# A change to a kernel

A Trainium2 kernel in raw Bass for eight cores. Each change is traced through the code before it is run; then its result is given, and at the end why.

## The inputs

From the reference program:

~~~python
kernel_name = 'mk_seq_postln_d1_jaxref_1024_58aef8'
def setup_inputs(seed: int = 0):
    np.random.seed(seed)
    _w = jnp.asarray
    def _L0_attn_setup():
        import jax, jax.numpy as jnp
        import numpy as np
        B, S, D, H = (2, 2048, 1024, 16)
        HD = D // H
        def _rope_cos_sin(seq_len, head_dim, base=10000.0):
            i = jnp.arange(head_dim // 2, dtype=jnp.float32)
            theta = base ** (-2.0 * i / head_dim)
            m = jnp.arange(seq_len, dtype=jnp.float32)
            ang = jnp.outer(m, theta)
            return (jnp.cos(ang), jnp.sin(ang))
        def _apply_rope(x, cos, sin):
            xr = x[..., 0::2]
            xi = x[..., 1::2]
            c = cos[None, :, None, :]
            s = sin[None, :, None, :]
            out_r = xr * c - xi * s
            out_i = xr * s + xi * c
            return jnp.stack([out_r, out_i], axis=-1).reshape(x.shape)
        key = jax.random.key(seed)
        ks = jax.random.split(key, 7)
        sc = 1.0 / np.sqrt(D)
        return {'x': jax.random.normal(ks[0], (B, S, D), dtype=jnp.float32), 'wq_w': jax.random.normal(ks[1], (D, D), dtype=jnp.float32) * sc, 'wq_b': jax.random.normal(ks[2], (D,), dtype=jnp.float32) * 0.01, 'wk_w': jax.random.normal(ks[3], (D, D), dtype=jnp.float32) * sc, 'wk_b': jax.random.normal(ks[4], (D,), dtype=jnp.float32) * 0.01, 'wv_w': jax.random.normal(ks[5], (D, D), dtype=jnp.float32) * sc, 'wv_b': jax.random.normal(ks[6], (D,), dtype=jnp.float32) * 0.01}
    _L0_attn_in = _L0_attn_setup()
    def _L0_ffn_setup():
        import jax, jax.numpy as jnp
        import numpy as np
        FP8_MAX = 448.0
        SCALE = 1.0
        _FP8_DTYPE = getattr(jnp, 'float8_e4m3fn', jnp.float16)
        def quantize_e4m3(t, scale):
            return jnp.clip(t / scale, -FP8_MAX, FP8_MAX).astype(_FP8_DTYPE)
        key = jax.random.key(seed)
        kx, kw = jax.random.split(key)
        B, N, C, F = (8, 4096, 1024, 1024)
        x = jax.random.normal(kx, (B, N, C), dtype=jnp.float32)
        weight = jax.random.normal(kw, (F, C), dtype=jnp.float32) * 0.02
        bias = jnp.zeros((F,), dtype=jnp.float32)
        return {'x': x, 'weight': weight, 'bias': bias}
    _L0_ffn_in = _L0_ffn_setup()
    _d = {
        "L0_attn_x": _L0_attn_in["x"],
        "L0_attn_wq_w": _L0_attn_in["wq_w"],
        "L0_attn_wq_b": _L0_attn_in["wq_b"],
        "L0_attn_wk_w": _L0_attn_in["wk_w"],
        "L0_attn_wk_b": _L0_attn_in["wk_b"],
        "L0_attn_wv_w": _L0_attn_in["wv_w"],
        "L0_attn_wv_b": _L0_attn_in["wv_b"],
        "L0_ffn_weight": _L0_ffn_in["weight"],
        "L0_ffn_bias": _L0_ffn_in["bias"],
    }
    _x0 = _d["L0_attn_x"]
    _d["L0_attn_x"] = jax.random.normal(jax.random.fold_in(jax.random.key(seed), 1), (8, 2048, 1024), dtype=_x0.dtype)
    del _x0
    return _d
~~~

## The kernel

This version passes the check below.

~~~python
import numpy as np
import ml_dtypes
import concourse.bass as bass
import concourse.mybir as mybir
from concourse.bass_utils import run_bass_kernel_spmd
from contextlib import ExitStack
F32 = mybir.dt.float32
BF16 = mybir.dt.bfloat16
F8 = mybir.dt.float8e4
AF = mybir.ActivationFunctionType
ALU = mybir.AluOpType
B, S, D, H, HD = 8, 2048, 1024, 16, 64
NT = S // 128
NC = D // 128
NP = H // 2
SHIFT = -8.0
EPS = 1e-5
SWAP = [k ^ 1 for k in range(32)]
NB = 32
NSTEP = NB * NT
SPLIT = 28
def block_of(b):
    if b < 16:
        return b // 8, (b % 8) // 2, b % 2
    if b < SPLIT:
        return 2 + b % 4 // 2, (b - 16) // 4, b % 2
    return 2 + b % 2, 3, (b - SPLIT) // 2
def q_block(p, c):
    return 8 * (p // 2) + 2 * c + p % 2 if p < 4 else 16 + 4 * c + p - 4
JOBS = []
JIDX = {}
FILL = {}
JEND = {}
MMS = {"K": 8, "Q": 8, "V": 16, "T": 4, "F": 8}
def place(job, n0, n1):
    j = len(JOBS)
    JOBS.append(job)
    JIDX[job] = j
    total = MMS[job[0]]
    lo = 0
    for n in range(n0, n1):
        hi = total * (n - n0 + 1) // (n1 - n0)
        if hi > lo:
            FILL.setdefault(n, []).append((j, lo, hi))
            lo = hi
    JEND[j] = n1 - 1
def place_run(jobs, n0, n1):
    ticks = 8 * len(jobs)
    t = 0
    for n in range(n0, n1):
        end = ticks * (n - n0 + 1) // (n1 - n0)
        while t < end:
            job, lo = jobs[t // 8], t % 8
            hi = min(8, lo + end - t)
            w = MMS[job[0]] // 8
            if lo == 0:
                JIDX[job] = len(JOBS)
                JOBS.append(job)
            j = JIDX[job]
            FILL.setdefault(n, []).append((j, lo * w, hi * w))
            t += hi - lo
            if hi == 8:
                JEND[j] = n
place(("K", 0, 0), -1, 0)
place(("Q", 0, 0), -1, 0)
for _n, _jobs in ((0, [("V", 0, 0), ("V", 0, 1)]), (1, [("K", 1, 0)]),
                  (2, [("Q", 1, 0), ("K", 0, 1)]), (3, [("V", 0, 2), ("V", 0, 3)]), (4, [("K", 1, 1)]),
                  (5, [("Q", 0, 1)]), (6, [("K", 0, 2)]), (7, [("V", 0, 4), ("V", 0, 5)]), (8, [("K", 1, 2)]),
                  (9, [("Q", 1, 1)]), (10, [("K", 0, 3)]), (11, [("V", 0, 6), ("V", 0, 7)]), (12, [("K", 1, 3)])):
    for _job in _jobs:
        place(_job, _n, _n + 1)
FIRST = len(JOBS)
_run = [("Q", _p, _c) for _c in (2, 3) for _p in (0, 1)]
for _g in (1, 2):
    _run += [("K", 2 * _g, _c) for _c in range(4)] + [("Q", 2 * _g, 0)] + [("V", _g, _i) for _i in range(8)]
    _run += [("K", 2 * _g + 1, _c) for _c in range(4)] + [("Q", 2 * _g + 1, 0)]
    if _g == 1:
        _run += [("Q", _p, _c) for _c in range(1, 4) for _p in (2, 3)]
place_run(_run, 13, 256)
_run = [("K", 6, _c) for _c in range(4)] + [("Q", 6, 0)] + [("V", 3, _i) for _i in range(8)]
_run += [("K", 7, _c) for _c in range(4)] + [("Q", 7, 0)]
place_run(_run, 256, 300)
place_run([("Q", _p, 1) for _p in range(4, 8)], 300, 322)
GROUPS = []
BN1, YQ, Y1, BN2, OUT, RS1, RS2 = {}, {}, {}, {}, {}, {}, {}
def at(table, n, what):
    table.setdefault(n, []).append(what)
def layernorm1(tiles, bn, rs, yq, y):
    GROUPS.append(tuple(tiles))
    at(RS1, rs, len(GROUPS) - 1)
    for k, t in enumerate(tiles):
        at(BN1, bn[k], t)
        at(YQ, yq[k], t)
        at(Y1, y[k], t)
def transpose(t, n):
    place(("T", t, 0), n, n + 1)
    place(("T", t, 1), n, n + 1)
def second(t, bn, rs, out):
    at(BN2, bn, t)
    at(RS2, rs, t)
    at(OUT, out, t)
layernorm1((0, 1), (322, 324), 327, (328, 329), (332, 336))
layernorm1((2, 3), (334, 339), 343, (345, 350), (347, 352))
layernorm1((4, 5), (386, 390), 393, (394, 400), (397, 404))
layernorm1((6, 7), (405, 409), 412, (414, 420), (416, 422))
layernorm1((8, 9), (450, 453), 456, (457, 461), (459, 463))
layernorm1((10, 11), (465, 469), 472, (473, 478), (475, 480))
layernorm1((12, 13), (483, 486), 489, (491, 496), (493, 498))
def tile(t, n, a, b):
    for half in range(2):
        place(("T", t + 1, half), n, n + a)
        place(("F", t, half), n + a, n + a + b)
        n += a + b
place(("Q", 4, 2), 323, 327)
place(("Q", 5, 2), 327, 331)
place(("T", 0, 0), 332, 334)
place(("T", 0, 1), 334, 336)
tile(0, 336, 2, 4)
tile(1, 348, 2, 4)
place(("Q", 6, 2), 360, 364)
tile(2, 364, 2, 4)
place(("Q", 7, 2), 376, 380)
place(("F", 3, 0), 380, 384)
place(("F", 3, 1), 385, 389)
place(("Q", 4, 3), 389, 394)
place(("Q", 5, 3), 394, 399)
place(("T", 4, 0), 399, 401)
place(("T", 4, 1), 401, 403)
tile(4, 403, 3, 4)
tile(5, 417, 3, 4)
place(("Q", 6, 3), 431, 435)
tile(6, 435, 3, 4)
place(("Q", 7, 3), 449, 454)
place(("F", 7, 0), 454, 458)
place(("F", 7, 1), 459, 463)
place(("T", 8, 0), 463, 465)
place(("T", 8, 1), 465, 467)
tile(8, 467, 2, 3)
tile(9, 477, 2, 3)
tile(10, 487, 1, 3)
tile(11, 496, 1, 3)
tile(12, 504, 1, 3)
place(("F", 13, 0), 514, 515)
place(("F", 13, 1), 515, 516)
for _t in range(12):
    _n = JEND[JIDX["F", _t, 1]]
    second(_t, _n + 1, _n + 4, _n + 6)
second(12, 512, 513, 517)
second(13, 518, 518, 519)
TAIL = 14
layernorm1((14, 15), (514, 514), 515, (516, 516), (518, 518))
for _t in (14, 15):
    transpose(_t, 518)
for _k, _t in enumerate((14, 15)):
    for _c2 in range(2):
        place(("F", _t, _c2), 519 + _k, 520 + _k)
    second(_t, 519 + _k, 519 + _k, 520 + _k)
NEND = 527
EVAC = {}
for _j in range(len(JOBS)):
    at(EVAC, JEND[_j], _j)
GROUP_OF = {t: gi for gi, ts in enumerate(GROUPS) for t in ts}
def on_act(j):
    kind = JOBS[j][0]
    return (j < FIRST and kind in "KQ") or (kind == "T" and JOBS[j][2] == 1)
def in_scores(j):
    return JOBS[j][0] == "T" and JOBS[j][1] >= TAIL
BANK, BEFORE = {}, {}
_turn = [j for j in range(len(JOBS)) if not in_scores(j)]
for _k, _j in enumerate(_turn):
    BANK[_j] = _k % 2
    BEFORE[_j] = _turn[_k - 2] if _k >= 2 else None
DVE_EVACS = np.cumsum([0 if on_act(j) else 1 for j in range(len(JOBS))]).tolist()
ACT_EVACS = np.cumsum([1 if on_act(j) else 0 for j in range(len(JOBS))]).tolist()
UNITS = [j for j, job in enumerate(JOBS) if job[0] in "KQ"]
UNIT = {JOBS[j]: u for u, j in enumerate(UNITS)}
PV_AT = {}
for _n in range(NSTEP + 2):
    _b, _kt = _n // NT, _n % NT
    if _b == 0 or _kt < 2 or _kt > 4 or _n >= NSTEP:
        PV_AT[_n] = [_n - 2] if _n >= 2 else []
    else:
        PV_AT[_n] = {2: [], 3: [_n - 3], 4: [_n - 3, _n - 2]}[_kt]
NORM_AT = {16 * (b + 1) + 1: b for b in range(NB)}
NRM_READ, NRM_DONE = [], []
for _b in range(NB):
    _base = NRM_DONE[-1] if _b else 0
    NRM_READ.append(_base + (3 if _b >= SPLIT else 2))
    NRM_DONE.append(NRM_READ[-1] + 1)
NQ = 16
QUANT_AT = {68 + 16 * (q // 2) + 6 * (q % 2): q for q in range(NQ)}
def needs(t):
    return 19 + 4 * (t // 4) if t < 12 else 29 + 2 * ((t - 12) // 2)
def build_nc():
    nc = bass.Bass("TRN2", target_bir_lowering=False)
    def hin(name, shape, dt=F32):
        return nc.dram_tensor(name, list(shape), dt, kind="ExternalInput").ap()
    x_h = hin("x", (4, 128, 4, D))
    xt_h = hin("xTc", (4, 128, NC, 512))
    wq_h = hin("wqg", (NP, 128, NC, 128))
    wk_h = hin("wkg", (NP, 128, NC, 128))
    wv_h = hin("wvg", (4, 128, NC, 256))
    wf_h = hin("wfh", (NQ, 128, 512))
    bq_h = hin("bq", (128, 8))
    bk_h = hin("bk", (128, 8))
    bv_h = hin("bvrep", (128, D))
    bf_h = hin("bfrep", (128, D))
    tab_h = hin("tab", (128, 4, 2, 512), BF16)
    eyb_h = hin("eyebf", (128, 128), BF16)
    out_h = nc.dram_tensor("out", [S, D], F32, kind="ExternalOutput").ap()
    base = 16512
    top = [base]
    def sb(name, shape, dt=F32, offset=None):
        size = int(np.prod(shape[1:])) * {F32: 4, BF16: 2, F8: 1}[dt]
        if offset is None:
            offset = top[0]
            top[0] += (size + 31) // 32 * 32
        return nc.alloc_sbuf_tensor_at(name, list(shape), dt, offset=offset)
    eyebf = sb("eyebf_s", (128, 128), BF16)
    eye8 = sb("eye8", (128, 128), F8)
    bq_s = sb("bq_s", (128, 8))
    bk_s = sb("bk_s", (128, 8))
    rc_s = sb("rc_s", (128, 8))
    bn = sb("bn", (128, 8, 12))
    mv = sb("mv", (128, 8, 2))
    lnv = sb("lnv", (128, 8))
    rstd = sb("rstd", (128, 8))
    xr = sb("xr", (128, NT, D))
    xT_at = top[0]
    xT = sb("xT", (128, 4, NC, 512), BF16)
    kT = sb("kT", (128, 2, 2, S), BF16)
    qT = sb("qT", (128, 8, 512), BF16)
    va = sb("va", (128, 2, NT, 260), BF16)
    tab = sb("tab_s", (128, 4, 2, 512), BF16)
    PT = sb("PT", (128, 4, 1024), BF16)
    wk = sb("wk", (128, 2, NC, 128), BF16)
    wq = sb("wq", (128, 4, NC, 128), BF16)
    wv = sb("wv", (128, NC, 256), BF16)
    wfq = sb("wfq", (128, NC, D), BF16)
    bv_s = sb("bv_s", (128, D))
    wst_at = top[0]
    wst = sb("wst", (128, 2, 512))
    w16 = sb("w16", (128, 512))
    w8 = sb("w8", (128, 3, 512), F8)
    wd = sb("wd", (128, 512), BF16)
    on_s = sb("on_s", (128, 512))
    raw = sb("raw", (128, 2, 512), BF16)
    t1 = sb("t1", (128, 512), BF16)
    t2 = sb("t2", (128, 512), BF16)
    t3 = sb("t3", (128, 512), BF16)
    assert top[0] <= 229344, top[0]
    zf = sb("zf", (128, 4, D), offset=xT_at)
    yqT = sb("yqT", (128, 2, NC, 128), BF16, offset=wst_at)
    yq8 = sb("yq8", (128, 2, D), F8, offset=wst_at + 4096)
    with ExitStack() as ctx:
        ps_sc = ctx.enter_context(nc.psum_tensor("ps_sc", [128, 2, 1024], F32))
        ps_pv = ctx.enter_context(nc.psum_tensor("ps_pv", [128, 2, 512], F32))
        ps_j = ctx.enter_context(nc.psum_tensor("ps_j", [128, 2, 512], F32))
        def sem(name):
            return ctx.enter_context(nc.semaphore(name))
        y_bias = sem("y_bias")
        ld_bias, ld_eye, ld_wv, ld_bvr = map(sem, ("ld_bias", "ld_eye", "ld_wv", "ld_bvr"))
        ld_bv0 = sem("ld_bv0")
        ld_tab = [sem("ld_tab%d" % c) for c in range(4)]
        ld_wk = [sem("ld_wk%d" % c) for c in range(2)]
        ld_wq = [sem("ld_wq%d" % c) for c in range(4)]
        ld_x0 = [sem("ld_x0_%d" % k) for k in range(2)]
        ld_x = [sem("ld_x%d" % c) for c in range(4)]
        ld_xr = [sem("ld_xr%d" % c) for c in range(4)]
        ld_wf = [sem("ld_wf%d" % c) for c in range(2)]
        ones_ok, eye8_ok, warm_ok = map(sem, ("ones_ok", "eye8_ok", "warm_ok"))
        job_mm, dve_out, act_out = map(sem, ("job_mm", "dve_out", "act_out"))
        rope = sem("rope")
        sc_done, exp_done, pv_done, nrm = map(sem, ("sc_done", "exp_done", "pv_done", "nrm"))
        wq_dve = sem("wq_dve")
        bn1, rs1, y_ok, yq_ok = map(sem, ("bn1", "rs1", "y_ok", "yq_ok"))
        bn2, rs2, o_ok = map(sem, ("bn2", "rs2", "o_ok"))
        st_out = [sem("st_out%d" % c) for c in range(4)]
        block = ctx.enter_context(nc.Block())
        def bank_of(j):
            if in_scores(j):
                _, t, half = JOBS[j]
                return ps_sc.ap()[:, t - TAIL, half * 512:half * 512 + 512]
            return ps_j.ap()[:, BANK[j], :]
        def evicted(e, j):
            if on_act(j):
                e.wait_ge(act_out, ACT_EVACS[j])
            else:
                e.wait_ge(dve_out, DVE_EVACS[j])
        def bank_free(e, j):
            if in_scores(j):
                e.wait_ge(exp_done, NSTEP)
            elif BEFORE[j] is not None:
                evicted(e, BEFORE[j])
        @block.sync
        def _(e):
            e.dma_start(out=bk_s[:], in_=bk_h).then_inc(ld_bias, 16)
            e.dma_start(out=bq_s[:], in_=bq_h).then_inc(ld_bias, 16)
            e.wait_ge(ld_wk[0], 16)
            e.dma_start(out=tab[:, 0], in_=tab_h[:, 0]).then_inc(ld_tab[0], 16)
            e.wait_ge(ld_wq[0], 16)
            e.dma_start(out=bv_s[:, 0:256], in_=bv_h[:, 0:256]).then_inc(ld_bv0, 16)
            e.wait_ge(ld_wq[1], 16)
            e.dma_start(out=tab[:, 1], in_=tab_h[:, 1]).then_inc(ld_tab[1], 16)
            e.wait_ge(ld_x[1], 16)
            e.dma_start(out=tab[:, 2], in_=tab_h[:, 2]).then_inc(ld_tab[2], 16)
            e.wait_ge(ld_x[2], 16)
            e.dma_start(out=tab[:, 3], in_=tab_h[:, 3]).then_inc(ld_tab[3], 16)
            e.wait_ge(ld_x[3], 16)
            e.dma_start(out=bv_s[:, 256:1024], in_=bv_h[:, 256:1024]).then_inc(ld_bvr, 16)
            e.dma_start(out=eyebf[:], in_=eyb_h).then_inc(ld_eye, 16)
            def load_wf(q):
                if q >= 2:
                    e.wait_ge(wq_dve, 6 * (q - 2) + 4)
                e.dma_start(out=wst[:, q % 2, :], in_=wf_h[q]).then_inc(ld_wf[q % 2], 16)
            e.wait_ge(sc_done, 40)
            load_wf(0)
            load_wf(1)
            for q in range(2, NQ):
                load_wf(q)
            for i in range(NT):
                e.wait_ge(o_ok, i + 1)
                e.dma_start(out=out_h[i * 128:(i + 1) * 128, :], in_=zf[:, i % 4, :]).then_inc(st_out[i % 4], 16)
            for c in range(4):
                e.wait_ge(st_out[c], 64)
        @block.gpsimd
        def _(e):
            e.dma_start(out=wk[:, 0], in_=wk_h[0]).then_inc(ld_wk[0], 16)
            for k in range(2):
                e.dma_start(out=xT[:, 0, 4 * k:4 * k + 4], in_=xt_h[0, :, 4 * k:4 * k + 4]).then_inc(ld_x0[k], 16)
            e.dma_start(out=wq[:, 0], in_=wq_h[0]).then_inc(ld_wq[0], 16)
            e.dma_start(out=wv[:], in_=wv_h[0]).then_inc(ld_wv, 16)
            e.dma_start(out=wk[:, 1], in_=wk_h[1]).then_inc(ld_wk[1], 16)
            e.dma_start(out=wq[:, 1], in_=wq_h[1]).then_inc(ld_wq[1], 16)
            e.memset(va.ap().rearrange("p b t (h d) -> p (b t h) d", d=65)[:, :, 64:65], 1.0).then_inc(ones_ok, 1)
            for c in range(1, 4):
                e.dma_start(out=xT[:, c], in_=xt_h[c]).then_inc(ld_x[c], 16)
            for c in range(4):
                e.dma_start(out=xr[:, 4 * c:4 * c + 4, :], in_=x_h[c]).then_inc(ld_xr[c], 16)
            def load_k(p):
                e.wait_ge(job_mm, JIDX["K", p - 2, 3] + 1)
                e.dma_start(out=wk[:, p % 2], in_=wk_h[p]).then_inc(ld_wk[p % 2], 16)
            def load_q(p):
                if p >= 4:
                    e.wait_ge(job_mm, JIDX["Q", p - 4, 3] + 1)
                e.dma_start(out=wq[:, p % 4], in_=wq_h[p]).then_inc(ld_wq[p % 4], 16)
            for g in range(1, 4):
                load_k(2 * g)
                e.wait_ge(job_mm, JIDX["V", g - 1, 7] + 1)
                e.dma_start(out=wv[:], in_=wv_h[g]).then_inc(ld_wv, 16)
                load_k(2 * g + 1)
                load_q(2 * g)
                load_q(2 * g + 1)
            for i in range(NT):
                e.wait_ge(y_ok, i + 1)
                if i:
                    e.wait_ge(y_bias, 16 * i)
                e.dma_start(out=xr[:, i, :], in_=bf_h, accum_op=ALU.add).then_inc(y_bias, 16)
        @block.tensor
        def _(e):
            e.wait_ge(ones_ok, 1)
            def job_part(j, lo, hi):
                job = JOBS[j]
                kind, total = job[0], MMS[job[0]]
                ps = bank_of(j)
                if lo == 0:
                    bank_free(e, j)
                if kind in "KQ":
                    _, p, c = job
                    w = wk[:, p % 2] if kind == "K" else wq[:, p % 4]
                    if lo == 0:
                        if kind == "K":
                            e.wait_ge(ld_wk[p % 2], 16 * (p // 2 + 1))
                        else:
                            e.wait_ge(ld_wq[p % 4], 16 * (p // 4 + 1))
                        if c:
                            e.wait_ge(ld_x[c], 16)
                    for cc in range(lo, hi):
                        if j == 0 and cc % 4 == 0:
                            e.wait_ge(ld_x0[cc // 4], 16)
                        i = e.matmul(ps, w[:, cc, :], xT[:, c, cc, :],
                                     start=(cc == 0), stop=(cc == NC - 1))
                elif kind == "V":
                    _, g, v = job
                    if lo == 0:
                        e.wait_ge(ld_wv, 16 * (g + 1))
                        if v >= 2:
                            e.wait_ge(ld_x[v // 2], 16)
                    for m in range(lo, hi):
                        st, cc = 2 * v + m // 8, m % 8
                        i = e.matmul(ps[:, (m // 8) * 256:(m // 8 + 1) * 256],
                                     xT[:, st // 4, cc, (st % 4) * 128:(st % 4 + 1) * 128], wv[:, cc, :],
                                     start=(m == 0), stop=(m == 15), skip_group_check=True)
                elif kind == "T":
                    _, t, half = job
                    if lo == 0:
                        e.wait_ge(yq_ok, t + 1)
                        e.wait_ge(eye8_ok, 1)
                    for m in range(lo, hi):
                        ct = 4 * half + m
                        i = e.matmul(ps[:, m * 128:(m + 1) * 128], yq8[:, t % 2, ct * 128:(ct + 1) * 128],
                                     eye8[:], start=True, stop=True)
                else:
                    _, t, c2 = job
                    if lo == 0:
                        evicted(e, JIDX["T", t, 0])
                        evicted(e, JIDX["T", t, 1])
                        e.wait_ge(wq_dve, 6 * NQ)
                    for cc in range(lo, hi):
                        i = e.matmul(ps, yqT[:, t % 2, cc, :], wfq[:, cc, c2 * 512:(c2 + 1) * 512],
                                     start=(cc == 0), stop=(cc == NC - 1))
                if hi == total:
                    i.then_inc(job_mm, 1)
            def scores(n):
                b, kt = n // NT, n % NT
                g, qc, hp = block_of(b)
                if n >= 2:
                    e.wait_ge(exp_done, n - 1)
                if b < SPLIT:
                    if kt == 0:
                        e.wait_ge(rope, 4 * (UNIT["Q", 2 * g + hp, qc] + 1))
                    if kt % 4 == 0 and qc == 0:
                        e.wait_ge(rope, 4 * (UNIT["K", 2 * g + hp, kt // 4] + 1))
                    for half in range(2):
                        r0 = half * 64
                        i = e.matmul(ps_sc[:, n % 2, half * 512:(half + 1) * 512],
                                     kT[r0:r0 + 64, g % 2, hp, kt * 128:(kt + 1) * 128],
                                     qT[r0:r0 + 64, q_block(2 * g + hp, qc) % 8, :],
                                     start=True, stop=True, tile_position=(r0, 0))
                else:
                    q0 = 256 * hp
                    if kt == 0:
                        e.wait_ge(rope, 4 * (UNIT["Q", 2 * g, qc] + 1))
                        e.wait_ge(rope, 4 * (UNIT["Q", 2 * g + 1, qc] + 1))
                    for m in range(4):
                        pr, half = m // 2, m % 2
                        r0 = half * 64
                        i = e.matmul(ps_sc[:, n % 2, half * 512 + pr * 256:half * 512 + pr * 256 + 256],
                                     kT[r0:r0 + 64, g % 2, pr, kt * 128:(kt + 1) * 128],
                                     qT[r0:r0 + 64, q_block(2 * g + pr, qc) % 8, q0:q0 + 256],
                                     start=True, stop=True, tile_position=(r0, 0))
                i.then_inc(sc_done, 1)
            def pv(n):
                b, kt = n // NT, n % NT
                g, qc, hp = block_of(b)
                e.wait_ge(exp_done, n + 1)
                if kt == 0 and b:
                    e.wait_ge(nrm, NRM_READ[b - 1])
                if kt % 2 == 0 and b in (0, 8, 16, 18):
                    evicted(e, JIDX["V", g, kt // 2])
                for half in range(2):
                    for t in range(4):
                        h = 2 * (hp if b < SPLIT else t // 2) + half
                        i = e.matmul(ps_pv[:, half, t * 65:t * 65 + 65],
                                     PT[:, n % 4, half * 512 + t * 128:half * 512 + (t + 1) * 128],
                                     va[:, g % 2, kt, h * 65:h * 65 + 65],
                                     start=(kt == 0 and t == 0), stop=(kt == NT - 1 and t == 3),
                                     skip_group_check=True)
                i.then_inc(pv_done, 1)
            for n in range(-1, NEND):
                if 0 <= n < NSTEP:
                    scores(n)
                for j, lo, hi in FILL.get(n, ()):
                    job_part(j, lo, hi)
                for m in PV_AT.get(n, ()):
                    pv(m)
        @block.scalar
        def _(e):
            def rstd_of(mv_sem, mv_count, s0, k, rs_sem, rs_count):
                e.wait_ge(mv_sem, mv_count)
                e.activation(lnv[:, s0:s0 + k], mv[:, s0:s0 + k, 1], AF.Ln, bias=EPS, scale=1.0).then_inc(rs_sem, 1)
                e.wait_ge(rs_sem, rs_count + 1)
                e.activation(rstd[:, s0:s0 + k], lnv[:, s0:s0 + k], AF.Exp, bias=0.0, scale=-0.5).then_inc(rs_sem, 1)
            e.wait_ge(warm_ok, 1)
            e.activation(lnv[:, 0:1], lnv[:, 0:1], AF.Exp, bias=0.0, scale=1.0)
            for n in range(-1, NEND):
                if 0 <= n < NSTEP:
                    e.wait_ge(sc_done, n + 1)
                    if n >= 4:
                        e.wait_ge(pv_done, n - 3)
                    e.activation(PT[:, n % 4, :], ps_sc[:, n % 2, :], AF.Exp,
                                 bias=SHIFT, scale=0.125).then_inc(exp_done, 1)
                for j in EVAC.get(n, ()):
                    if on_act(j):
                        e.wait_ge(job_mm, j + 1)
                        if JOBS[j][0] == "T":
                            _, t, half = JOBS[j]
                            if t >= 2:
                                e.wait_ge(job_mm, JIDX["F", t - 2, 1] + 1)
                            elif t == 0:
                                e.wait_ge(wq_dve, 6 * NQ)
                            e.activation(yqT.ap()[:, t % 2, 4 * half:4 * half + 4, :],
                                         bank_of(j).rearrange("p (c t) -> p c t", t=128),
                                         AF.Copy, bias=0.0, scale=1.0).then_inc(act_out, 1)
                        else:
                            kind, p, c = JOBS[j]
                            u = UNIT[JOBS[j]]
                            if u == 0:
                                e.wait_ge(ld_bias, 32)
                            if u >= 2:
                                e.wait_ge(rope, 4 * (u - 2) + 2)
                            bias_s = bk_s if kind == "K" else bq_s
                            e.activation(raw[:, u % 2, :], bank_of(j), AF.Identity,
                                         bias=bias_s[:, p:p + 1], scale=1.0).then_inc(act_out, 1)
                for gi in RS1.get(n, ()):
                    ts = GROUPS[gi]
                    rstd_of(bn1, 3 * (ts[-1] + 1), ts[0] % 4, len(ts), rs1, 2 * gi)
                for t in RS2.get(n, ()):
                    rstd_of(bn2, 3 * (t + 1), 4 + t % 4, 1, rs2, 2 * t)
        @block.vector
        def _(e):
            e.memset(lnv[:, 0:1], 0.0).then_inc(warm_ok, 1)
            def evac(j):
                job = JOBS[j]
                kind = job[0]
                ps = bank_of(j)
                e.wait_ge(job_mm, j + 1)
                if kind in "KQ":
                    _, p, c = job
                    u = UNIT[job]
                    e.wait_ge(rope, 4 * (u - 2) + 2)
                    bias_s = bk_s if kind == "K" else bq_s
                    e.tensor_scalar_add(raw[:, u % 2, :], ps, bias_s[:, p:p + 1]).then_inc(dve_out, 1)
                elif kind == "V":
                    _, g, v = job
                    if g == 0:
                        e.wait_ge(ld_bv0, 16)
                    else:
                        e.wait_ge(ld_bvr, 16)
                    if g >= 2:
                        e.wait_ge(pv_done, 128 * (g - 1))
                    e.wait_ge(ones_ok, 1)
                    dst = va.ap()[:, g % 2, 2 * v:2 * v + 2, :].rearrange("p t (h d) -> p t h d", d=65)[:, :, :, 0:64]
                    bv = bv_s.ap()[:, g * 256:(g + 1) * 256].rearrange("p (o h d) -> p o h d", o=1, d=64)
                    e.tensor_add(dst, ps.rearrange("p (t h d) -> p t h d", t=2, d=64),
                                 bv.to_broadcast([128, 2, 4, 64])).then_inc(dve_out, 1)
                elif kind == "T":
                    _, t, half = job
                    if t >= 2:
                        e.wait_ge(job_mm, JIDX["F", t - 2, 1] + 1)
                    elif t == 0:
                        e.wait_ge(wq_dve, 6 * NQ)
                    e.tensor_copy(yqT.ap()[:, t % 2, 4 * half:4 * half + 4, :],
                                  ps.rearrange("p (c t) -> p c t", t=128)).then_inc(dve_out, 1)
                else:
                    _, t, c2 = job
                    e.wait_ge(y_bias, 16 * (t + 1))
                    if t >= 4:
                        e.wait_ge(st_out[t % 4], 16 * (t // 4))
                    e.tensor_add(zf[:, t % 4, c2 * 512:(c2 + 1) * 512], ps,
                                 xr[:, t, c2 * 512:(c2 + 1) * 512]).then_inc(dve_out, 1)
            def rope_unit(u):
                kind, p, c = JOBS[UNITS[u]]
                g = p // 2
                evicted(e, UNITS[u])
                e.wait_ge(ld_tab[c], 16)
                if u >= 1:
                    e.wait_ge(rope, 4 * u)
                e.tensor_mul(t1[:], raw[:, u % 2, :], tab[:, c, 0, :]).then_inc(rope, 1)
                e.tensor_mul(t2[:], raw[:, u % 2, :], tab[:, c, 1, :]).then_inc(rope, 1)
                e.wait_ge(rope, 4 * u + 2)
                e.stream_shuffle(t3.ap().bitcast(F32), t2.ap().bitcast(F32),
                                 mask=SWAP).then_inc(rope, 1)
                e.wait_ge(rope, 4 * u + 3)
                if kind == "K":
                    if g >= 2:
                        e.wait_ge(sc_done, 128 * (g - 1))
                    dst = kT[:, g % 2, p % 2, c * 512:(c + 1) * 512]
                else:
                    if g >= 1:
                        e.wait_ge(sc_done, 16 * (q_block(p, c) - 7))
                    dst = qT[:, q_block(p, c) % 8, :]
                e.tensor_add(dst, t1[:],
                             t3[:]).then_inc(rope, 1)
            def norm(b):
                g, qc, hp = block_of(b)
                k = NRM_DONE[b - 1] if b else 0
                rc = rc_s.ap().rearrange("p (h t one) -> p h t one", h=2, one=1)
                acc = ps_pv.ap()[:, :, 0:260].rearrange("p h (t d) -> p h t d", d=65)
                e.wait_ge(pv_done, (b + 1) * NT)
                if b:
                    e.wait_ge(nrm, k)
                e.reciprocal(rc, acc[:, :, :, 64:65]).then_inc(nrm, 1)
                e.wait_ge(nrm, k + 1)
                if b < SPLIT:
                    on = on_s.ap().rearrange("p (h t d) -> p h t d", h=2, t=4)
                    e.tensor_mul(on, acc[:, :, :, 0:64], rc.to_broadcast([128, 2, 4, 64])).then_inc(nrm, 1)
                    e.wait_ge(nrm, k + 2)
                    e.wait_ge(ld_xr[qc], 16)
                    c0 = (4 * g + 2 * hp) * 64
                    xsl = xr.ap()[:, qc * 4:qc * 4 + 4, c0:c0 + 128].rearrange("p t (h d) -> p h t d", h=2)
                    e.tensor_add(xsl, xsl, on).then_inc(nrm, 1)
                else:
                    on = on_s.ap().rearrange("p (q r h d) -> p h r q d", q=2, r=2, h=2)
                    for h in range(2):
                        e.tensor_mul(on[:, h], acc[:, h, :, 0:64].rearrange("p (r q) d -> p r q d", r=2),
                                     rc[:, h].rearrange("p (r q) one -> p r q one", r=2).to_broadcast(
                                         [128, 2, 2, 64])).then_inc(nrm, 1)
                    e.wait_ge(nrm, k + 3)
                    t0 = 12 + 2 * hp
                    xsl = xr[:, t0:t0 + 2, g * 256:(g + 1) * 256]
                    e.tensor_add(xsl, xsl, on_s.ap().rearrange("p (q c) -> p q c", q=2)).then_inc(nrm, 1)
            def quant(q):
                w = wst[:, q % 2, :]
                k = 6 * q
                e.wait_ge(ld_wf[q % 2], 16 * (q // 2 + 1))
                if q:
                    e.wait_ge(wq_dve, k)
                e.tensor_scalar(w16[:], w, 0.0625, 28.0, ALU.mult, ALU.min).then_inc(wq_dve, 1)
                e.tensor_scalar(w8[:, 0, :], w, 1.0, -1.0, ALU.min, ALU.max, saturate=False).then_inc(wq_dve, 1)
                e.wait_ge(wq_dve, k + 1)
                e.tensor_scalar(w8[:, 1, :], w16[:], -28.0, 1.0, ALU.max, ALU.mult,
                                saturate=False).then_inc(wq_dve, 1)
                e.tensor_scalar(w8[:, 2, :], w16[:], 0.0625, -0.0625, ALU.min, ALU.max,
                                saturate=False).then_inc(wq_dve, 1)
                e.wait_ge(wq_dve, k + 4)
                e.tensor_sub(wd[:], w8[:, 1, :], w8[:, 2, :]).then_inc(wq_dve, 1)
                e.wait_ge(wq_dve, k + 5)
                e.scalar_tensor_tensor(wfq[:, q // 2, (q % 2) * 512:(q % 2 + 1) * 512], wd[:], 16.0, w8[:, 0, :],
                                       ALU.mult, ALU.add).then_inc(wq_dve, 1)
            def bn_tile(src, slot, done, count):
                e.bn_stats(bn[:, slot, 0:6], src[:, 0:512]).then_inc(done, 1)
                e.bn_stats(bn[:, slot, 6:12], src[:, 512:1024]).then_inc(done, 1)
                e.wait_ge(done, count + 2)
                e.bn_aggr(mv[:, slot, :], bn[:, slot, :]).then_inc(done, 1)
            def fp8(i):
                s = i % 4
                e.wait_ge(rs1, 2 * (GROUP_OF[i] + 1))
                if i >= 2:
                    e.wait_ge(job_mm, JIDX["T", i - 2, 1] + 1)
                else:
                    e.wait_ge(wq_dve, 6 * NQ)
                e.tensor_scalar(yq8[:, i % 2, :], xr[:, i, :], mv[:, s, 0:1], rstd[:, s:s + 1],
                                ALU.subtract, ALU.mult, saturate=False).then_inc(yq_ok, 1)
            def first_norm(i):
                s = i % 4
                e.wait_ge(yq_ok, i + 1)
                e.tensor_scalar(xr[:, i, :], xr[:, i, :], mv[:, s, 0:1], rstd[:, s:s + 1],
                                ALU.subtract, ALU.mult).then_inc(y_ok, 1)
            late = []
            for n in range(-1, NEND):
                for j in EVAC.get(n, ()):
                    if not on_act(j):
                        evac(j)
                    if j in UNITS:
                        late.append(UNITS.index(j))
                if n in NORM_AT:
                    norm(NORM_AT[n])
                if n < 16 or n >= NSTEP or n % 16 not in (15, 0):
                    for u in late:
                        rope_unit(u)
                    late = []
                if n == 38:
                    e.wait_ge(ld_eye, 16)
                    e.tensor_copy(eye8[:], eyebf[:], saturate=False).then_inc(eye8_ok, 1)
                if n in QUANT_AT:
                    quant(QUANT_AT[n])
                for i in BN1.get(n, ()):
                    e.wait_ge(nrm, NRM_DONE[needs(i)])
                    if i >= 4:
                        e.wait_ge(y_ok, i - 3)
                    bn_tile(xr[:, i, :], i % 4, bn1, 3 * i)
                for i in YQ.get(n, ()):
                    fp8(i)
                for i in Y1.get(n, ()):
                    first_norm(i)
                for i in BN2.get(n, ()):
                    evicted(e, JIDX["F", i, 1])
                    if i >= 4:
                        e.wait_ge(o_ok, i - 3)
                    bn_tile(zf[:, i % 4, :], 4 + i % 4, bn2, 3 * i)
                for i in OUT.get(n, ()):
                    s = 4 + i % 4
                    e.wait_ge(rs2, 2 * (i + 1))
                    e.tensor_scalar(zf[:, i % 4, :], zf[:, i % 4, :], mv[:, s, 0:1], rstd[:, s:s + 1],
                                    ALU.subtract, ALU.mult).then_inc(o_ok, 1)
    return nc
def _host_prep(L0_attn_wq_w, L0_attn_wq_b, L0_attn_wk_w, L0_attn_wk_b,
               L0_attn_wv_w, L0_attn_wv_b, L0_ffn_weight, L0_ffn_bias):
    def columns(w, width):
        a = np.asarray(w).T.reshape(NC, 128, D // width, width)
        return np.ascontiguousarray(a.transpose(2, 1, 0, 3))
    wqg = columns(L0_attn_wq_w, 128)
    wkg = columns(L0_attn_wk_w, 128)
    wvg = columns(L0_attn_wv_w, 256)
    wfT = np.asarray(L0_ffn_weight).T.reshape(NC, 128, 2, 512)
    wfh = np.ascontiguousarray(wfT.transpose(0, 2, 1, 3).reshape(NQ, 128, 512))
    bq = np.ascontiguousarray(np.asarray(L0_attn_wq_b).reshape(8, 128).T)
    bk = np.ascontiguousarray(np.asarray(L0_attn_wk_b).reshape(8, 128).T)
    bvrep = np.ascontiguousarray(np.broadcast_to(np.asarray(L0_attn_wv_b)[None, :], (128, D)))
    bfrep = np.ascontiguousarray(np.broadcast_to(np.asarray(L0_ffn_bias)[None, :], (128, D)))
    i = np.arange(HD // 2, dtype=np.float32)
    theta = (np.float32(10000.0) ** (np.float32(-2.0) * i / np.float32(HD))).astype(np.float32)
    m = np.arange(S, dtype=np.float32)
    ang = np.outer(m, theta).astype(np.float32)
    d = np.arange(128) % HD
    cos = np.cos(ang).astype(np.float32).T[d // 2].reshape(128, 4, 512)
    sign = np.where(d % 2 == 0, np.float32(1.0), np.float32(-1.0))[:, None, None]
    sin = sign * np.sin(ang).astype(np.float32).T[d // 2].reshape(128, 4, 512)
    tab = np.ascontiguousarray(np.stack([cos, sin], axis=2).astype(ml_dtypes.bfloat16))
    eyebf = np.eye(128, dtype=ml_dtypes.bfloat16)
    return dict(wqg=wqg, wkg=wkg, wvg=wvg, wfh=wfh, bq=bq, bk=bk, bvrep=bvrep, bfrep=bfrep,
                tab=tab, eyebf=eyebf)
def kernel(L0_attn_x, L0_attn_wq_w, L0_attn_wq_b, L0_attn_wk_w, L0_attn_wk_b,
           L0_attn_wv_w, L0_attn_wv_b, L0_ffn_weight, L0_ffn_bias):
    shared = _host_prep(L0_attn_wq_w, L0_attn_wq_b, L0_attn_wk_w, L0_attn_wk_b,
                        L0_attn_wv_w, L0_attn_wv_b, L0_ffn_weight, L0_ffn_bias)
    x = np.asarray(L0_attn_x, dtype=np.float32)
    nc = build_nc()
    in_maps = []
    for b in range(B):
        m = dict(shared)
        m["x"] = np.ascontiguousarray(x[b].reshape(4, 4, 128, D).transpose(0, 2, 1, 3))
        m["xTc"] = np.ascontiguousarray(x[b].reshape(4, 512, NC, 128).transpose(0, 3, 2, 1))
        in_maps.append(m)
    res = run_bass_kernel_spmd(nc, in_maps, core_ids=list(range(B)))
    out = np.stack([np.asarray(r["out"]) for r in res.results], axis=0)
    return out.astype(np.float32)
~~~

## The check

Each version is built for the chip and then run in the instruction-level simulator with its race detector on. The run must end, and the outputs must be finite and agree with the reference within bounds. A version can fail by a data race, a semaphore race, a deadlock, NaN or inf, wrong values, a read of memory that it has not written, or a refusal by the build. The simulator fills memory that was never written with NaN and refuses most reads of bytes that still belong to an earlier tile.

## Change 1, to the kernel above

~~~diff
--- before.py
+++ after.py
@@ -156,6 +156,17 @@
         place(("F", _t, _c2), 519 + _k, 520 + _k)
     second(_t, 519 + _k, 519 + _k, 520 + _k)
 NEND = 527
+for _n in range(16, NSTEP, 2):
+    _parts = FILL.pop(_n, []) + FILL.pop(_n + 1, [])
+    _one = []
+    for _j, _lo, _hi in _parts:
+        if _one and _one[-1][0] == _j:
+            _one[-1] = (_j, _one[-1][1], _hi)
+        else:
+            _one.append((_j, _lo, _hi))
+        JEND[_j] = max(JEND[_j], _n + 1) if JEND[_j] in (_n, _n + 1) else JEND[_j]
+    if _one:
+        FILL[_n + 1] = _one
 EVAC = {}
 for _j in range(len(JOBS)):
     at(EVAC, JEND[_j], _j)
@@ -174,13 +185,21 @@
 ACT_EVACS = np.cumsum([1 if on_act(j) else 0 for j in range(len(JOBS))]).tolist()
 UNITS = [j for j, job in enumerate(JOBS) if job[0] in "KQ"]
 UNIT = {JOBS[j]: u for u, j in enumerate(UNITS)}
-PV_AT = {}
-for _n in range(NSTEP + 2):
-    _b, _kt = _n // NT, _n % NT
-    if _b == 0 or _kt < 2 or _kt > 4 or _n >= NSTEP:
-        PV_AT[_n] = [_n - 2] if _n >= 2 else []
+PV_PRE, PV_POST = {}, {}
+for _m in range(NSTEP - 2):
+    _b, _kt = _m // NT, _m % NT
+    if _b and _kt == 0:
+        at_pre, at_post = [], [_m + 3, _m + 4]
+    elif _b and _kt == 1:
+        at_pre, at_post = [_m + 3], [_m + 3]
+    elif _b and _kt == 2:
+        at_pre, at_post = [_m + 3], [_m + 3]
     else:
-        PV_AT[_n] = {2: [], 3: [_n - 3], 4: [_n - 3, _n - 2]}[_kt]
+        at_pre, at_post = [_m + 2], [_m + 2]
+    for _n in at_pre:
+        PV_PRE.setdefault(_n, []).append(_m)
+    for _n in at_post:
+        PV_POST.setdefault(_n, []).append(_m)
 NORM_AT = {16 * (b + 1) + 1: b for b in range(NB)}
 NRM_READ, NRM_DONE = [], []
 for _b in range(NB):
@@ -440,30 +459,50 @@
                                      qT[r0:r0 + 64, q_block(2 * g + pr, qc) % 8, q0:q0 + 256],
                                      start=True, stop=True, tile_position=(r0, 0))
                 i.then_inc(sc_done, 1)
-            def pv(n):
+            def pv_ready(n):
                 b, kt = n // NT, n % NT
-                g, qc, hp = block_of(b)
                 e.wait_ge(exp_done, n + 1)
                 if kt == 0 and b:
                     e.wait_ge(nrm, NRM_READ[b - 1])
                 if kt % 2 == 0 and b in (0, 8, 16, 18):
-                    evicted(e, JIDX["V", g, kt // 2])
+                    evicted(e, JIDX["V", block_of(b)[0], kt // 2])
+            def pv_matmul(n, half, t, r0, rows, first, last):
+                b, kt = n // NT, n % NT
+                g, qc, hp = block_of(b)
+                h = 2 * (hp if b < SPLIT else t // 2) + half
+                return e.matmul(ps_pv[:, half, t * 65:t * 65 + 65],
+                                PT[r0:r0 + rows, n % 4, half * 512 + t * 128:half * 512 + (t + 1) * 128],
+                                va[r0:r0 + rows, g % 2, kt, h * 65:h * 65 + 65],
+                                start=(kt == 0 and t == 0 and first), stop=(kt == NT - 1 and t == 3 and last),
+                                skip_group_check=True, tile_position=(r0, 0))
+            passes = {}
+            def pv_pass(n, swap):
+                done = n in passes
+                passes[n] = True
+                if not done:
+                    pv_ready(n)
+                for t in range(4):
+                    pv_matmul(n, swap, t, 0, 64, not done, done)
+                    i = pv_matmul(n, 1 - swap, t, 64, 64, not done, done)
+                if done:
+                    i.then_inc(pv_done, 1)
+            def pv(n):
+                pv_ready(n)
                 for half in range(2):
                     for t in range(4):
-                        h = 2 * (hp if b < SPLIT else t // 2) + half
-                        i = e.matmul(ps_pv[:, half, t * 65:t * 65 + 65],
-                                     PT[:, n % 4, half * 512 + t * 128:half * 512 + (t + 1) * 128],
-                                     va[:, g % 2, kt, h * 65:h * 65 + 65],
-                                     start=(kt == 0 and t == 0), stop=(kt == NT - 1 and t == 3),
-                                     skip_group_check=True)
+                        i = pv_matmul(n, half, t, 0, 128, True, True)
                 i.then_inc(pv_done, 1)
             for n in range(-1, NEND):
+                for m in PV_PRE.get(n, ()):
+                    pv_pass(m, n % 2)
                 if 0 <= n < NSTEP:
                     scores(n)
+                for m in PV_POST.get(n, ()):
+                    pv_pass(m, 1 - n % 2)
+                if n in (NSTEP, NSTEP + 1):
+                    pv(n - 2)
                 for j, lo, hi in FILL.get(n, ()):
                     job_part(j, lo, hi)
-                for m in PV_AT.get(n, ()):
-                    pv(m)
         @block.scalar
         def _(e):
             def rstd_of(mv_sem, mv_count, s0, k, rs_sem, rs_count):
~~~

### Trace

1. The diff, in order.
 - New loop over `FILL`/`JEND` for `_n` in 16..510: each even step's projection work moves into the odd step after it. Touches job order, `job_mm`, `ps_j`, evacuation steps.
 - `PV_AT` becomes `PV_PRE`/`PV_POST`: each PV index m below 510 is listed twice.
 - `pv` is split into `pv_ready`, `pv_matmul`, `pv_pass`. Touches `ps_pv` (2 banks), `PT`, `va`, `pv_done`, `nrm`, `exp_done`.
 - The tensor loop becomes PRE, scores, POST, then jobs; `pv(510)` and `pv(511)` run at n = 512, 513.

2. Does merging break job order, on which `job_mm` counts? `_parts` is step n's list, then step n+1's, and adjacent pieces of one job join with the same lo and last hi. Placement is in increasing j along the steps, so j still rises; `lo == 0` and `hi == total` are each met once. `EVAC` is built after the loop, so it sees the new `JEND`. Order holds.

3. Does the one-step delay hang DVE? K/Q units go to `late`, which is not run at n%16 of 15 or 0, and `evac` of unit u waits `rope, 4*(u-2)+2`. A hang needs three unit evacuations before `late` runs. The densest run is 256..300: 18 jobs in 44 steps, ends 258, 260, 263, 265, 268, 270, ... 290, 292, 295, 297, 299, becoming 259, 261, 263, 265, 269, then V jobs to 287, then K7 at 291, 293, 295, 297 and Q7 at 299. No K/Q end there has n%16 = 15 or 0. Elsewhere units stand at least about five steps apart, and at most one is pending.

4. Could a unit moved to n%16 = 15 be needed by scores of the next step? Its rope would then run only after the norm at n%16 = 1, whose `pv_done` wait is met only by PV work following those scores. Deferred cases: Q(5,0) ends at 255, rope at 257, first used by block 17 at 272. Q(5,3) moves 398 to 399, rope at 401, used by block 28 at 448. The tightest others: K(7,3) at 297 and Q(7,0) at 299, used at 304; Q(7,3) at 453, used at 464. All are early enough.

5. Transposes and FFN. `F` waits for both `T` evacuations, which can now fall one step later, in an odd step. The half-1 copy is on ACT, after exp(n+1), which waits `pv_done, n - 2`. That PV must precede the jobs on PE: POST(n+1) does, since the latest second pass is at m+4 for kt = 0. So ACT arrives and F proceeds. `BN2` was set at old `JEND`+1, now possibly the evacuation's own step (F(3,1): 388 to 389, BN2 at 389); DVE runs `evac` before `BN2` in a step. `fp8(7)` at 420 waits for T(5,1), now ending by 413; `fp8(11)` at 478 waits for T(9,1), at 473. Closed.

6. PV schedule by hand. Block 0, m=0: PRE(2), POST(2). Its V(0,0) is a step-0 job; m=4 at PRE(6) needs V(0,2) from step 3, m=8 at 10 needs step 7, m=12 at 14 needs step 11. Block 1: m=16 at POST(19) and POST(20); m=17 at PRE/POST(20); m=18 and m=19 both at PRE/POST(21); m=20 at 22. Only a second pass does `then_inc(pv_done, 1)`, and these end in order 16, 17, 18, 19. Last: m=509 at 511, then 510 and 511 whole at 512 and 513. The count reaches 512.

7. Waits around it. PRE(n) needs at most `exp_done` n-1, as scores(n) does. exp(20) needs `pv_done` 17, that is m=16 finished, at POST(20) after scores(20), and nothing before it on PE needs exp(20). POST(19) waits `nrm` for block 0, whose norm is at DVE step 17 and needs `pv_done` 16: m=15 is finished at POST(17). No cycle. PT slot n%4 is released only by the second pass; the Trainium skill's TensorE page states that matmuls complete in program order, so the last matmul's increment covers the earlier ones.

8. Are all products counted once? Swap 0: rows 0-63 into half 0, rows 64-127 into half 1; swap 1 exchanges them. PRE and POST of one n use opposite swaps; m=16 uses 1-19%2 = 0 and 1-20%2 = 1. Both halves get both row sets.

9. Is a bank cleared twice, or seeded late? `start` needs kt == 0, t == 0 and the first pass. For m=16, POST(19) starts both banks, one from each row tile. m=17's first pass at PRE(20) comes later and adds; m=16's second pass adds without start. The clear covers a bank, and t=1..3 then overwrite on clear bits, as the skill's PSUM page describes. Values agree.

10. Do different row tiles write one bank at the same time? That page says such pairs collide and software must separate them. Inside a pass, tile 0 and tile 64 use opposite banks. POST(19) has swap 0 and PRE(20) swap 0: same tile per bank. The assignment flips only between PRE(20) and POST(20), with scores(20) between: a 512-column matmul on each tile into `ps_sc` banks, against 65 columns of PV. So tile 0 reaches the bank tile 64 had only after a much longer matmul of its own. No semaphore marks the flip; the separation rests on program order and that matmul. At 512 the full-row matmul uses both row groups, so it cannot run beside either tile.

11. Operand legality: 64 partitions starting at 0 or 64, `tile_position` (0,0) or (64,0), output from partition 0, 65 columns in one bank. The whole form passes (0,0) with 128 rows. Start partitions match the tile rows.

12. Weighing: order, counts, waits and sums close. The riskiest new access is the POST write into a bank that the other row tile wrote in PRE, closed by `scores(n)` standing between them and by the parity of `n % 2`. A bank conflict reported there is the leading alternative; a pass is expected.

Verdict before the run: it passes the check (chance of passing: 69 in 100).

### Result

The version failed with a data race.

~~~text
PsumBankConflict: PSUM bank conflict (core 0): PE WRITE(ps_pv) and the earlier PE WRITE(ps_pv) both use PSUM bank 5, partitions 0-31, and nothing orders them: the earlier instruction is PE instruction #68 and engine PE is only synchronized with PE instructions through #34. PSUM collision: two Tensor Engine matmuls from different row tiles (stationary operands at SBUF partitions 64 and 0, tiling mode 64x128) write the same PSUM bank quadrant (partitions 0-127 and 0-127) without ordering. The PE array runs different row tiles of one tiling mode concurrently; on trn2 this is NRT error 1004 (PSUM_COLLISION) at 4 or more fp32 columns per matmul and silently wrong sums at 1-2 columns.
Prior Instruction I-337 :  PE Matmult out=[dt.float32@ps_pv_set+707:[[1024, 128], [1, 65]]] in=[dt.bfloat16@va_56_set+532545:[[8320, 64], [1, 65]], dt.bfloat16@PT_58_set+263040:[[4096, 64], [1, 128]]] start_tensor_calc=False stop_tensor_calc=False tile_size=(64, 128) tile_position=(64, 0) 
Current Instruction I-341 :  PE Matmult out=[dt.float32@ps_pv_set+512:[[1024, 128], [1, 65]]] in=[dt.bfloat16@va_56_set+65:[[8320, 64], [1, 65]], dt.bfloat16@PT_58_set+512:[[4096, 64], [1, 128]]] start_tensor_calc=False stop_tensor_calc=False tile_size=(64, 128) tile_position=(0, 0) 
~~~

## Trying a fix

The message names two writes of bank 5, the second bank of `ps_pv`. I-337, PE instruction #68, has offset 707 = 512 + 3*65 and position (64, 0): the last matmul of m=0 in PRE(2), swap 0. I-341 has offset 512 and position (0, 0): the first matmul of POST(2), swap 1. Only `scores(2)` stands between them, and its wait on `exp_done` covers PE work only through #34. Step 10 saw this flip but took program order and a long matmul for ordering. The line `pv_pass(m, 1 - n % 2)` sets it off, at every PRE/POST flip, including steps 20 and 21 of the 16-step pattern. A repair must make each POST after a flip wait for the last first pass. Every second pass lies there, so `pv_pass` is the one place.

~~~diff
--- before.py
+++ after.py
@@ -291,4 +291,5 @@
         job_mm, dve_out, act_out = map(sem, ("job_mm", "dve_out", "act_out"))
         rope = sem("rope")
+        pv_first = sem("pv_first")
         sc_done, exp_done, pv_done, nrm = map(sem, ("sc_done", "exp_done", "pv_done", "nrm"))
         wq_dve = sem("wq_dve")
@@ -480,11 +481,12 @@
                 done = n in passes
                 passes[n] = True
-                if not done:
+                if done:
+                    e.wait_ge(pv_first, len(passes))
+                else:
                     pv_ready(n)
                 for t in range(4):
                     pv_matmul(n, swap, t, 0, 64, not done, done)
                     i = pv_matmul(n, 1 - swap, t, 64, 64, not done, done)
-                if done:
-                    i.then_inc(pv_done, 1)
+                i.then_inc(pv_done if done else pv_first, 1)
             def pv(n):
                 pv_ready(n)
~~~

`len(passes)` equals the first passes issued: 1 at POST(2), 18 at POST(20), 20 at POST(21). All are earlier on PE, so the wait cannot deadlock, and later increments follow it. PRE(n+1) keeps the assignment of POST(n), and POST(19) that of POST(17), so no other flip exists. `pv_done` keeps its count. The remaining risk is the switch to full-row matmuls at 512 after row-tiled ones, or a fault in the merged jobs that this one hid. Chance of passing: 85 in 100.

The patched version passed the check.

The run confirms that waiting for `pv_first` before every second pass removes the reported conflict, and the check found no second fault; the patched version was not run on a chip. The text before the patch credits #34 to the wrong wait. The `exp_done` wait in `scores(2)` covers PE work only through #18, the last matmul of `scores(0)`. #34 is the last matmul of job V(0,0), which PE waits for through `evicted`. It cures the fault: the opposite row tile starts on a bank only after the first pass has finished. Both passes and the merged jobs stay. It gives up any overlap of the two passes across a flip. At steps 20 and 21 the second of two equal waits is redundant.

## Why change 1 failed

The rule that decides is in the PSUM page and in the message: matmuls of different row tiles may not write one PSUM bank at the same time, and software must order them. Between different row tiles of one tiling mode, queue order is not enough. Before the change every PV matmul used all 128 rows, so queue order sufficed.

Chip harm is unclear: an overlapping pair raises status 1004, but here a 512-column score matmul on tile 0 lies between and may separate them (not run).

The trace in hindsight. Step 10 went wrong. It found the kind of place, "The assignment flips only between PRE(20) and POST(20)", and admitted "No semaphore marks the flip; the separation rests on program order and that matmul", then accepted a duration as an order. The PSUM page it cited leaves ordering between row tiles to software, and the TensorE page says that matmuls on different row groups run concurrently. Seeing that no `wait_ge` between `pv_pass(m, n % 2)` and `pv_pass(m, 1 - n % 2)` can be met only after the first pass would have settled it. The trip at n = 2 already flips; step 10 took n = 20. Step 12 repeats the error when it calls the POST write closed by the `scores(n)` between the passes and by the parity of `n % 2`, although it rightly names a bank conflict there as the leading alternative. The patched version supplies the missing wait.

A smaller slip in step 10: from `SPLIT` on, each row tile gets two 256-column score matmuls, not one of 512. Step 3 overstates the spacing of the units: before step 13 they end up to two in one step, and Q(4,2) and Q(5,2) end at 327 and 331. Its conclusion holds, since no two units end within one pair of deferred steps. In step 4, `scores` first reads K(7,3) at 316, though the `rope` wait for Q(7,0) at 304 already covers it.

To carry over. When a change splits one PSUM accumulation over row tiles and the tiles swap banks, look for a semaphore wait on the earlier tile's completion or an explicit drain at each swap; intervening matmuls on the same queue are not that ordering.
